# A change to a kernel

A Trainium2 kernel in raw Bass. Each change is traced through the code before it is run; then its result is given, and at the end why.

## The inputs

The reference program's inputs, by name, type and shape:

~~~text
x: float32 [8, 256, 512]
ctx_2048: float32 [8, 256, 512]
L0_xattn_Wq: float32 [512, 512]
L0_xattn_Wk: float32 [128, 512]
L0_xattn_Wv: float32 [128, 512]
L0_xattn_Wfc: float32 [512, 512]
L0_xattn_bfc: float32 [512]
L0_ffn_gate_weight: float32 [8, 512]
L0_ffn_gate_w: float32 [8, 352, 512]
L0_ffn_up_w: float32 [8, 352, 512]
L0_ffn_down_w: float32 [8, 512, 352]
L0_ffn_sh_gate_w: float32 [704, 512]
L0_ffn_sh_up_w: float32 [704, 512]
L0_ffn_sh_down_w: float32 [512, 704]
~~~

## The kernel

This version passes the check below. Parts that the changes do not touch are left out, as marked.

~~~python
from contextlib import ExitStack
import concourse.bass as bass
from concourse import mybir
F32 = mybir.dt.float32
BF16 = mybir.dt.bfloat16
I32 = mybir.dt.int32
ALU = mybir.AluOpType
ACT = mybir.ActivationFunctionType
AX = mybir.AxisListType
P = 128
D = 512
KD = D // P
BATCH, SEQ = 8, 256
T = BATCH * SEQ
TILES = T // P
HEADS, GROUPS, HD = 32, 8, 16
HPG = HEADS // GROUPS
SCALE = HD ** -0.5
EPS = 1e-5
NE, F = 8, 352
SH = 2
FT = [(0, 128), (128, 128), (256, 96)]
GU_W = KD * 2 * F
DN_W = len(FT) * D
SLOTS = 2 * T // P + NE - 1
BLOCKS, BT = 4, 512
TPB = BT // P
KQ = 1 + KD
# ... lines 29 to 32 left out
UH = HEADS // 2
UG = UH // HPG
UNITS = 2 * BATCH
FILLS = 4
VW = 32
FREE = 16
EARLY = TILES // 2
PA, PB, PC = SH * EARLY, SLOTS, SH * (TILES - EARLY)
def build(nc, x, ctxT, wqT, wkvT, wfcT, bfc, gwT, wgu, wdn, wdt, out):
# ... lines 42 to 45 left out
    v_dram = dram("v_dram", (TILES, P, GROUPS * VW))
    v_blocks = v_dram.rearrange("(n a) p c -> n p a c", a=TPB)
    neg_max = dram("neg_max", (UNITS, 3, 2 * UH, P), BF16)
# ... lines 49 to 56 left out
    out_tiles = out.rearrange("(t p) d -> t p d", p=P)
    slot_x_tiles = slot_x.rearrange("(t p) d -> t p d", p=P)
    slot_y_tiles = slot_y.rearrange("(t p) d -> t p d", p=P)
    with ExitStack() as ctx:
        def sb(name, shape, dt=F32):
            return ctx.enter_context(nc.sbuf_tensor("sb_" + name, shape, dt))
        def sem(name):
            return ctx.enter_context(nc.semaphore(name))
        bank = [ctx.enter_context(nc.psum_tensor(f"bank{i}", [P, 512], F32)) for i in range(8)]
        weights = sb("weights", [P, (NE + SH) * (GU_W + DN_W)])
        GU0, DN0 = 0, NE * GU_W
        SHGU0 = NE * (GU_W + DN_W)
        SHDN0 = SHGU0 + SH * GU_W
        def words(at, n):
            return weights[:, at:at + n]
        q_words, k_words, v_words, p_words = UH * SEQ // 2, UG * SEQ // 2, 2 * UG * VW, 2 * HPG * SEQ
        at = 0
        q_st = [words(at + s * q_words, q_words).bitcast(BF16).rearrange("p (h t) -> p h t", h=UH) for s in range(4)]
        at += 4 * q_words
        k_st = [words(at + s * k_words, k_words).bitcast(BF16).rearrange("p (g t) -> p g t", g=UG) for s in range(4)]
        at += 4 * k_words
        v_st = [words(at + s * v_words, v_words).rearrange("p (k g c) -> p k g c", k=2, g=UG) for s in range(4)]
        at += 4 * v_words
# ... lines 80 to 94 stand in the diff
        at += KD * 2 * P
        parts = [words(at + s * 768, 768).bitcast(BF16).rearrange("p (s t) -> p s t", s=3) for s in range(2)]
        at += 2 * 768
        rest = [words(at + s * BT, BT) for s in range(2)]
        at += 2 * BT
# ... lines 100 to 105 stand in the diff
        at += KD * D
        a_in = [words(at + s * D, D) for s in range(2)]
        at += 2 * D
        oT = [words(at + s * D, D).rearrange("p (k t) -> p k t", k=KD) for s in range(2)]
        at += 2 * D
        bfc_sb = words(at, D)
        at += D
        assert at == SHGU0
        assert P3_0 >= NE * GU_W
        rows = sb("rows", [P, 8 * D])
        def row(i):
            return rows[:, i * D:(i + 1) * D]
        ident = sb("ident", [P, P])
        tri = sb("tri", [P, P])
        ones = sb("ones", [P, P])
        lower = sb("lower", [P, NE, NE])
        iota_f = sb("iota_f", [P, SLOTS + 1])
        gw_sb = sb("gw_sb", [P, KD, NE])
        zero_row = sb("zero_row", [P, D])
        stats = sb("stats", [P, TPB, 6])
        mv = sb("mv", [P, TPB, 2])
        var_e = sb("var_e", [P, TPB])
        std = sb("std", [P, TPB])
        rs_a = sb("rs_a", [P, TPB])
        rs_b = sb("rs_b", [P, TPB])
        rstd = sb("rstd", [P, TPB])
        attn_u = [row(i).rearrange("p (q n) -> p q n", q=2) for i in range(2)]
        o_raw = [rows[:, 2 * D + s * SEQ:2 * D + (s + 1) * SEQ] for s in range(2)]
        mx = [rows[:, 3 * D + s * 2 * UH:3 * D + (s + 1) * 2 * UH].rearrange("p (h q) -> p h q", h=UH) for s in range(2)]
        o_rec = rows[:, 3 * D + 4 * UH:3 * D + 4 * UH + 2 * HPG].rearrange("p (q h) -> p q h", q=2)
# ... lines 136 to 141 stand in the diff
        cmp_a = rows[:, 4 * D:6 * D]
        cmp_b = rows[:, 6 * D:8 * D]
        h_sb = [sb(f"h{i}", [P, F]) for i in range(2)]
        sil = [sb(f"sil{i}", [P, F]) for i in range(2)]
        hT = [sb(f"hT{i}", [P, len(FT), P]) for i in range(2)]
        logits = sb("logits", [P, TILES, NE])
        score = sb("score", [P, TILES, NE])
        wsel = sb("wsel", [P, TILES, NE])
        sel = sb("sel", [P, TILES, NE])
        pos = sb("pos", [P, TILES, NE])
        run_a = sb("run_a", [P, TILES, NE])
        run_b = sb("run_b", [P, TILES, NE])
        t_tile = sb("t_tile", [P, 4, TILES])
        gmax = sb("gmax", [P, TILES, NE // 2])
        grank = sb("grank", [P, TILES, NE // 2])
        cnt = sb("cnt", [P, 6, NE])
        slot_e = sb("slot_e", [P, 2, SLOTS + 1])
        run_c = sb("run_c", [P, TILES])
        tile_cmp = sb("tile_cmp", [P, (SLOTS + 1) * NE])
        w1 = sb("w1", [P, TILES])
        w2 = sb("w2", [P, TILES])
        p1_i = sb("p1_i", [P, TILES], I32)
        p2_i = sb("p2_i", [P, TILES], I32)
        gu_off = sb("gu_off", [P, SLOTS + 1], I32)
        dn_off = sb("dn_off", [P, SLOTS + 1], I32)
        w_kv, w_q, w_fc, w_gate = sem("w_kv"), sem("w_q"), sem("w_fc"), sem("w_gate")
        w_shared, w_routed = sem("w_shared"), sem("w_routed")
        consts = sem("consts")
        zeroed = sem("zeroed")
        step = sem("step")
        pstep = sem("pstep")
        pool_passed, dve_passed = sem("pool_passed"), sem("dve_passed")
        x_ld = [sem(f"x_ld{s}") for s in range(2)]
        c_ld = [sem(f"c_ld{s}") for s in range(2)]
        var_done, std_done, ln_done = sem("var_done"), sem("std_done"), sem("ln_done")
        xT_ready, xT_free = sem("xT_ready"), sem("xT_free")
        kq_ready, v_ready, v_free = sem("kq_ready"), sem("v_ready"), sem("v_free")
        part1, rest_done, part3 = sem("part1"), sem("rest_done"), sem("part3")
        parts_st = [sem(f"parts_st{s}") for s in range(2)]
        v_st_dma = [sem(f"v_st_dma{s}") for s in range(2)]
# ... lines 182 to 188 stand in the diff
        st_ready, exp_done, pv_ready, pv_evac = sem("st_ready"), sem("exp_done"), sem("pv_ready"), sem("pv_evac")
        attn_done = sem("attn_done")
        attn_st = [sem(f"attn_st{s}") for s in range(2)]
        a_ld = [sem(f"a_ld{s}") for s in range(2)]
        r_ld = [sem(f"r_ld{s}") for s in range(2)]
        ota_ready, ota_evac, fc_ready, xb_done = sem("ota_ready"), sem("ota_evac"), sem("fc_ready"), sem("xb_done")
        x2_done, var2_done, std2_done, ln2_done = sem("x2_done"), sem("var2_done"), sem("std2_done"), sem("ln2_done")
        lnt_ready, lnt_evac, gate_ready, gate_evac = sem("lnt_ready"), sem("lnt_evac"), sem("gate_ready"), sem("gate_evac")
        x2_stored = [sem(f"x2_stored{s}") for s in range(2)]
        xn2_stored = [sem(f"xn2_stored{s}") for s in range(2)]
        lnt_stored = [sem(f"lnt_stored{s}") for s in range(2)]
        soft_in, soft_exp, sel_done, pre_ready, slots_done, offs_done = (
            sem("soft_in"), sem("soft_exp"), sem("sel_done"), sem("pre_ready"), sem("slots_done"), sem("offs_done"))
        sc_ld = [sem(f"sc_ld{s}") for s in range(2)]
        sc_st = [sem(f"sc_st{s}") for s in range(2)]
        sx_ld = [sem(f"sx_ld{s}") for s in range(2)]
        x2_ld = [sem(f"x2_ld{s}") for s in range(2)]
        base_st = [sem(f"base_st{s}") for s in range(2)]
        g_ready, u_ready, sil_done, h_done = sem("g_ready"), sem("u_ready"), sem("sil_done"), sem("h_done")
        ht_ready, ht_evac, dn_done, y_evac = sem("ht_ready"), sem("ht_evac"), sem("dn_done"), sem("y_evac")
        slot_ld = [sem(f"slot_ld{s}") for s in range(2)]
        xt_ready, xt_evac = sem("xt_ready"), sem("xt_evac")
# ... lines 211 to 216 left out
        YB0, YC0 = EARLY, EARLY + SLOTS
        GU_BANKS = [(0, 1), (2, 3)]
        Y_BANKS = [4, 5]
        HT_BANK, XT_BANK = 6, 7
        block = ctx.enter_context(nc.Block())
        @block.sync
        def _(sp):
            def load_block(n):
                s = n % 2
                if n >= 2:
                    sp.wait_ge(v_ready, n - 1)
                sp.dma_start(cxT[s], ctxT[n]).then_inc(c_ld[s], 16)
                if n >= 2:
                    sp.wait_ge(xT_ready, TPB * (n - 1))
                sp.dma_start(x_in[s], x_blocks[n]).then_inc(x_ld[s], 16)
            sp.dma_start(wkv_sb, wkvT).then_inc(w_kv, 16)
            load_block(0)
            sp.dma_start(wq_sb, wqT).then_inc(w_q, 16)
            load_block(1)
            def store_parts(n, l):
                sp.wait_ge(part3, KQ * n + l + 1)
                dst = k_parts if l == 0 else q_parts[:, (l - 1) * P:l * P]
# ... lines 239 to 253 stand in the diff
                        q_st[s][HD * i:HD * (i + 1)],
                        q_parts[PARTS_Q[i], half * UH * HD:(half + 1) * UH * HD, bass.ds(b * SEQ, SEQ)]
                        .rearrange("(h d) t -> d h t", d=HD)).then_inc(st_ld[s], 16)
                    sp.dma_start(
                        k_st[s][HD * i:HD * (i + 1)],
                        k_parts[PARTS_K[i], half * UG * HD:(half + 1) * UG * HD, bass.ds(b * SEQ, SEQ)]
                        .rearrange("(g d) t -> d g t", d=HD)).then_inc(st_ld[s], 16)
                for kt in range(2):
# ... lines 262 to 267 stand in the diff
                             neg_max[bass.ds(v, 1)].rearrange("o s r c -> (o s) (r c)")).then_inc(nm_in[s], 16)
            def store_attn(u, b, half, n):
# ... lines 270 to 282 stand in the diff
                sp.dma_start(words(dn, 2 * D), wdn[e]).then_inc(w_shared, 16)
                sp.dma_start(words(dn + 2 * D, D)[0:FT[2][1]], wdt[e]).then_inc(w_shared, 16)
            with sp.Fori(0, 3) as i:
                sp.dma_start(slot_x_tiles[bass.ds(i * (SLOTS // 3), SLOTS // 3)].rearrange("t p d -> p t d"),
                             zero_row[:].unsqueeze(1).broadcast_to([P, SLOTS // 3, D])).then_inc(zeroed, 16)
                for r in range(4):
                    u = i * 4 + (1 + r)
# ... lines 290 to 300 stand in the diff
                sp.dma_start(a_in[s], attn_dram[bass.ds(b, 1), s].rearrange("o p d -> (o p) d")).then_inc(a_ld[s], 16)
            def load_res_rows(b, s):
                sp.dma_start(res_in[s], x_tiles[bass.ds(b * 2 + s, 1)].rearrange("o p d -> (o p) d")).then_inc(r_ld[s], 16)
            def load_gate_up(e, s):
                half = GU_W // 2
                sp.dma_start(weights[:, bass.ds(e * GU_W + (GU0 + s * half), half)],
                             wgu[bass.ds(e, 1), :, s * half:(s + 1) * half].rearrange("o p n -> (o p) n")
                             ).then_inc(w_routed, 16)
            def tile_of(dram_tiles, t):
                return dram_tiles[bass.ds(t, 1)].rearrange("o p d -> (o p) d")
            def store_lnT(t, s):
                sp.wait_ge(lnt_evac, t + 1)
                sp.dma_start(tile_of(xnT_dram, t), lnT[s]).then_inc(lnt_stored[s], 16)
            def store_x2(t, s):
                sp.wait_ge(x2_done, t + 1)
                sp.dma_start(tile_of(x2_dram, t), x2_sb[s]).then_inc(x2_stored[s], 16)
            def store_xn2(t, s):
                sp.wait_ge(ln2_done, t + 1)
                sp.dma_start(tile_of(xn2_dram, t), xn2_sb[s]).then_inc(xn2_stored[s], 16)
            for s in range(2):
                load_attn(0, s)
                load_res_rows(0, s)
# ... lines 323 to 353 left out
            for s in range(2):
                sp.wait_ge(lnt_stored[s], FREE + 16 * TILES // 2)
                sp.wait_ge(x2_stored[s], FREE + 16 * TILES // 2)
                sp.wait_ge(xn2_stored[s], FREE + 16 * TILES // 2)
# ... lines 358 to 370 left out
            def load_down(e):
                dn = DN0 + e * DN_W
# ... lines 373 to 433 left out
        def _(pool):
# ... lines 435 to 454 left out
            def cut(n, i, s, l):
                par = (KQ * s + l) % 2
                pool.wait_ge(rest_done, KQ * n + (KQ + l + 1))
                pool.sem_inc(pool_passed, 1)
                nc.gpsimd.tensor_copy(parts[par][:, 1, :], rest[par]).then_inc(pstep, 1)
                pool.wait_ge(pstep, KQ * n + (7 + l + 1))
                nc.gpsimd.tensor_tensor(parts[par][:, 2, :], rest[par], parts[par][:, 1, :],
                                        ALU.subtract).then_inc(part3, 1)
            with pool.Fori(0, BLOCKS // 2) as i:
                for s in range(2):
                    for l in range(KQ):
                        cut(i * 2 + s, i, s, l)
            pool.wait_ge(part3, KQ * BLOCKS)
            for s in range(4):
                nc.gpsimd.memset(k_st[s][STACK:ROWS], 1.0).then_inc(kones, 1)
            pstep0 = 7 + KQ * BLOCKS
            def cut_max(v, par):
                pool.wait_ge(nm_rest_done, v + 1)
                pool.sem_inc(pool_passed, 1)
                nc.gpsimd.tensor_copy(nm[par][:, 1, :], nm_rest[par]).then_inc(pstep, 1)
                pool.wait_ge(pstep, v + (pstep0 + 1))
                nc.gpsimd.tensor_tensor(nm[par][:, 2, :], nm_rest[par], nm[par][:, 1, :],
                                        ALU.subtract).then_inc(nm_done, 1)
                pool.wait_ge(nm_done, v + 1)
                pool.sem_inc(pool_passed, 1)
                nc.gpsimd.dma_start(neg_max[bass.ds(v, 1)].rearrange("o s r c -> r (o s) c"),
                                    nm[par]).then_inc(nm_out[par], 16)
            with pool.Fori(0, UNITS // 2) as i:
# ... lines 483 to 498 left out
            for s in range(2):
                pool.wait_ge(y_st[s], FREE + 16 * ((SLOTS + 1 - s) // 2))
# ... lines 501 to 510 left out
        def _(act):
            for stored in parts_st + v_st_dma + lnt_stored:
                act.sem_inc(stored, FREE)
            act.wait_ge(consts, 2)
            def cut_first(n, i, s, l):
                par, uses = (KQ * s + l) % 2, (KQ * s + l) // 2
                act.wait_ge(kq_ready, KQ * n + (l + 1))
                act.wait_ge(parts_st[par], i * (16 * KQ) + (FREE + 16 * uses))
                nc.scalar.copy(parts[par][:, 0, :], bank[l][:]).then_inc(part1, 1)
            with act.Fori(0, BLOCKS // 2) as i:
                for s in range(2):
# ... lines 522 to 525 left out
                    act.wait_ge(v_ready, n + 1)
                    act.wait_ge(v_st_dma[s], i * 16 + FREE)
                    nc.scalar.copy(v_blk[s][:, :, :, 0:HD],
                                   bank[5][:].rearrange("p (a g c) -> p a g c", a=TPB, g=GROUPS)).then_inc(v_free, 1)
                    for a in range(TPB):
                        act.wait_ge(xT_ready, n * TPB + (a + 1))
                        nc.scalar.copy(xnT[s][:, :, a * P:(a + 1) * P],
                                       bank[6 + a % 2][:].rearrange("p (k t) -> p k t", k=KD)).then_inc(xT_free, 1)
                    act.wait_ge(v_free, n + 2)
                    act.dma_start(v_blocks[bass.ds(n, 1)].rearrange("o p a c -> (o p) a c"),
                                  v_blk[s].rearrange("p a g c -> p a (g c)")).then_inc(v_st_dma[s], 16)
                    for l in range(1, KQ):
                        cut_first(n, i, s, l)
            def attn_act(G, fill_G=True, first=False, evac=True, par=0):
                if fill_G:
                    for f in range(FILLS):
                        kt, pair = f // 2, f % 2
                        act.wait_ge(st_ready, G * FILLS + (f + 1))
                        if f == 0 and not first:
                            act.wait_ge(pv_ready, G - 1)
                        nc.scalar.activation(probs[par][:, kt, pair * 512:(pair + 1) * 512], bank[2 + f][:], ACT.Exp,
                                             scale=SCALE).then_inc(exp_done, 1)
                if evac:
                    act.wait_ge(pv_ready, G)
                    if not first:
                        act.wait_ge(ot_ready, G - 2)
                    nc.scalar.copy(o_raw[1 - par], bank[6][:, 0:SEQ]).then_inc(pv_evac, 1)
            for G in range(UG):
                attn_act(G, first=(G < 3), evac=(G > 0), par=G % 2)
            with act.Fori(0, 3) as i:
                for r in range(4 * UG):
                    attn_act(i * (4 * UG) + (UG + r), par=r % 2)
            with act.Fori(0, 3) as i:
                for j in range(UG):
                    attn_act(i * UG + (13 * UG + j), par=j % 2)
            attn_act(UNITS * UG, fill_G=False, par=0)
            def ot_evac(t, s):
                act.wait_ge(ota_ready, t + 1)
                nc.scalar.copy(oT[s], bank[s][:].rearrange("p (k t) -> p k t", k=KD)).then_inc(ota_evac, 1)
            def lnt_out(t, s, stored):
                act.wait_ge(lnt_ready, t + 1)
                act.wait_ge(lnt_stored[s], stored * 16 + FREE)
                nc.scalar.copy(lnT[s], bank[4 + s][:]).then_inc(lnt_evac, 1)
            def gate_out(t, s):
                act.wait_ge(gate_ready, t + 1)
                nc.scalar.copy(logits[:, bass.ds(t, 1), :], bank[6 + s][:, 0:NE].unsqueeze(1)).then_inc(gate_evac, 1)
            def std2(t):
                act.wait_ge(var2_done, t + 1)
                nc.scalar.activation(std[:, 0:1], var_e[:, 0:1], ACT.Sqrt).then_inc(std2_done, 1)
            ot_evac(0, 0)
            for t in range(2):
                ot_evac(t + 1, (t + 1) % 2)
                std2(t)
# ... lines 579 to 595 left out
            def silu(w, par):
                act.wait_ge(g_ready, w + 1)
                if not (isinstance(w, int) and w < 2):
                    act.wait_ge(h_done, w - 1)
                nc.scalar.activation(sil[par][:], bank[GU_BANKS[par][0]][:, 0:F], ACT.Silu).then_inc(sil_done, 1)
            def ht_out(w, par):
                act.wait_ge(ht_ready, w + 1)
                if not (isinstance(w, int) and w < 2):
                    act.wait_ge(dn_done, w - 1)
                nc.scalar.copy(hT[par][:, 0:2, :], bank[HT_BANK][:, 0:2 * P].rearrange("p (j t) -> p j t", j=2))
                nc.scalar.copy(hT[par][0:FT[2][1], 2, :], bank[HT_BANK][0:FT[2][1], 2 * P:3 * P]).then_inc(ht_evac, 1)
# ... lines 607 to 616 left out
            assert TOTAL % 2 == 1
            ht_out(TOTAL - 1, 0)
        @block.tensor
        def _(pe):
            pe.wait_ge(consts, 2)
            pe.wait_ge(w_kv, 16)
            def project(l, n, lhs, rhs_):
                if not (isinstance(n, int) and n == 0):
                    pe.wait_ge(rest_done, n * KQ + (l + 1))
                for k in range(KD):
                    mm = nc.tensor.matmul(bank[l][:], lhs(k), rhs_[:, k, :], start=(k == 0), stop=(k == KD - 1))
                mm.then_inc(kq_ready, 1)
            with pe.Fori(0, BLOCKS // 2) as i:
                for s in range(2):
# ... lines 631 to 634 left out
                    for a in range(TPB):
                        for k in range(KD):
                            mm = nc.tensor.matmul(bank[5][:, a * P:(a + 1) * P], cxT[s][:, k, a * P:(a + 1) * P],
                                                  wkv_sb[:, k, P:2 * P], start=(k == 0), stop=(k == KD - 1))
                    mm.then_inc(v_ready, 1)
                    for a in range(TPB):
                        pe.wait_ge(ln_done, n * TPB + (a + 1))
                        pe.wait_ge(xT_free, n * TPB + (a + 1))
                        for k in range(KD):
                            tr = nc.tensor.transpose(bank[6 + a % 2][:, k * P:(k + 1) * P],
                                                     x_in[s][:, a, k * P:(k + 1) * P], ident[:])
                        tr.then_inc(xT_ready, 1)
                    pe.wait_ge(w_q, 16)
                    pe.wait_ge(xT_free, n * TPB + (2 + TPB))
                    for m in range(KD):
                        project(1 + m, n, lambda k: wq_sb[:, k, m * P:(m + 1) * P], xnT[s])
            pe.wait_ge(rest_done, KQ * (BLOCKS + 1))
            pe.wait_ge(xT_free, TILES + 2)
            pe.wait_ge(v_free, BLOCKS + 1)
            pe.wait_ge(kones, 4)
            def max_fill(v, s, j, f, first=False):
                qt, pair = f // 2, f % 2
                if not (first and j == 0 and f < 2):
                    pe.wait_ge(max_done, v * (FILLS * UG) + (FILLS * j + f - 1))
                for c in range(2):
                    mm = nc.tensor.matmul(bank[f % 2][:, c * SEQ:(c + 1) * SEQ],
# ... lines 661 to 670 stand in the diff
                if not first:
                    pe.wait_ge(exp_done, G * FILLS + (f + 1 - FILLS))
                nc.tensor.matmul(bank[2 + f][:], k_st[s][0:ROWS, j, kt * P:(kt + 1) * P],
                                 q_st[s][0:ROWS, HPG * j + 2 * pair:HPG * j + 2 * pair + 2, :]
                                 .rearrange("p h t -> p (h t)"), start=True, stop=True).then_inc(st_ready, 1)
            def pv_part(G, s, j, f):
# ... lines 677 to 701 stand in the diff
                for j in range(UG):
                    G = u * UG + j
                    for f in range(FILLS):
# ... lines 705 to 737 stand in the diff
                pe.wait_ge(a_ld[s], n * 16 + 16)
                if not (isinstance(t, int) and t < 2):
                    pe.wait_ge(ota_evac, t - 1)
                for k in range(KD):
                    tr = nc.tensor.transpose(bank[s][:, k * P:(k + 1) * P], a_in[s][:, k * P:(k + 1) * P], ident[:])
                tr.then_inc(ota_ready, 1)
            def out_project(t, s):
                pe.wait_ge(ota_evac, t + 1)
                if not (isinstance(t, int) and t < 2):
                    pe.wait_ge(x2_done, t - 1)
                for k in range(KD):
                    mm = nc.tensor.matmul(bank[2 + s][:], oT[s][:, k, :], wfc_sb[:, k, :],
                                          start=(k == 0), stop=(k == KD - 1))
                mm.then_inc(fc_ready, 1)
            def ln_transpose(t, s):
                pe.wait_ge(ln2_done, t + 1)
                if not (isinstance(t, int) and t < 2):
                    pe.wait_ge(lnt_evac, t - 1)
                for k in range(KD):
                    tr = nc.tensor.transpose(bank[4 + s][:, k * P:(k + 1) * P], xn2_sb[s][:, k * P:(k + 1) * P],
                                             ident[:])
                tr.then_inc(lnt_ready, 1)
            def gate(t, s):
                pe.wait_ge(lnt_evac, t + 1)
                if not (isinstance(t, int) and t < 2):
                    pe.wait_ge(gate_evac, t - 1)
                for k in range(KD):
                    mm = nc.tensor.matmul(bank[6 + s][:, 0:NE], lnT[s][:, k * P:(k + 1) * P], gw_sb[:, k, :],
                                          start=(k == 0), stop=(k == KD - 1))
                mm.then_inc(gate_ready, 1)
# ... lines 768 to 793 left out
            pe.wait_ge(w_shared, 16 * 3 * SH)
            def gate_up(w, par, x_T, gu):
                if not (isinstance(w, int) and w < 2):
                    pe.wait_ge(h_done, w - 1)
                for which, ready in ((0, g_ready), (1, u_ready)):
                    for k in range(KD):
                        mm = nc.tensor.matmul(bank[GU_BANKS[par][which]][:, 0:F], x_T[:, k * P:(k + 1) * P],
                                              gu(k, which), start=(k == 0), stop=(k == KD - 1))
                    mm.then_inc(ready, 1)
            def down(w, par, n, ypar, dn, begin=True, end=True):
# ... lines 804 to 809 left out
                if begin and not (isinstance(n, int) and n < 2):
                    pe.wait_ge(y_evac, n - 1)
                for j, (f0, fs) in enumerate(FT):
                    mm = nc.tensor.matmul(bank[Y_BANKS[ypar]][:], hT[par][0:fs, j, :], dn(j, fs),
                                          start=(begin and j == 0), stop=(end and j == len(FT) - 1))
                mm.then_inc(dn_done, 1)
            def shared_gu(c):
                return lambda k, which: words(SHGU0 + c * GU_W + (2 * k + which) * F, F)
            def shared_dn(c):
                return lambda j, fs: words(SHDN0 + c * DN_W + j * D, D)[0:fs]
            def routed_gu(m):
                off = pe.value_load(gu_off[0:1, bass.ds(m, 1)], min_val=0, max_val=(NE - 1) * GU_W)
                return lambda k, which: weights[:, bass.ds(off + (GU0 + (2 * k + which) * F), F)]
            def routed_dn(m):
                off = pe.value_load(dn_off[0:1, bass.ds(m, 1)], min_val=0, max_val=(NE - 1) * DN_W)
# ... lines 825 to 850 left out
            def slot_transpose(m, s, n):
                pe.wait_ge(slot_ld[s], n * 16 + 16)
                if not (isinstance(m, int) and m == 0):
# ... lines 854 to 903 left out
        def _(dve):
            def chain(start):
                count = [0]
                def link(ins, relay=False):
# ... lines 908 to 910 left out
                    if relay:
                        dve.sem_inc(dve_passed, 1)
# ... lines 913 to 921 left out
            dve.sem_inc(xT_free, 2)
            dve.sem_inc(rest_done, KQ)
            dve.sem_inc(v_free, 1)
            for stored in attn_st + x2_stored + xn2_stored + y_st:
                dve.sem_inc(stored, FREE)
            LN_STEPS = 7
            with dve.Fori(0, BLOCKS // 2) as i:
                for s in range(2):
# ... lines 930 to 933 left out
                        st = nc.vector.bn_stats(stats[:, a, :], x_in[s][:, a, :])
                    link(st, relay=True)
                    for a in range(TPB):
                        st = nc.vector.bn_aggr(mv[:, a, :], stats[:, a, :])
                    link(st)
                    nc.vector.tensor_scalar(var_e[:], mv[:, :, 1], EPS, None, ALU.add).then_inc(var_done, 1)
                    dve.wait_ge(std_done, n + 1)
                    newton(link, TPB)
                    for a in range(TPB):
                        nc.vector.tensor_scalar(x_in[s][:, a, :], x_in[s][:, a, :], mv[:, a, 0:1], rstd[:, a:a + 1],
                                                ALU.subtract, ALU.mult).then_inc(ln_done, 1)
                    for l in range(KQ):
                        par = (KQ * s + l) % 2
                        dve.wait_ge(part1, n * KQ + (l + 1))
                        nc.vector.tensor_tensor(rest[par], bank[l][:], parts[par][:, 0, :],
                                                ALU.subtract).then_inc(rest_done, 1)
            links = BLOCKS * LN_STEPS
            def reduce(v, par, j, f):
                qt, pair = f // 2, f % 2
                dve.wait_ge(max_ready, v * (FILLS * UG) + (FILLS * j + f + 1))
                nc.vector.tensor_reduce(mx[par][:, HPG * j + 2 * pair:HPG * j + 2 * pair + 2, qt:qt + 1],
                                        bank[f % 2][:].rearrange("p (c k) -> p c k", c=2), AX.X,
# ... lines 956 to 969 stand in the diff
                    dve.wait_ge(attn_st[half], b * 16 + FREE)
                src = bank[7][:, 0:2 * P].rearrange("p (q h c) -> p q h c", q=2, c=VW)
                nc.vector.reciprocal(o_rec, src[:, :, :, HD]).then_inc(rec_done, 1)
                dve.wait_ge(rec_done, G + 1)
                nc.vector.tensor_tensor(
# ... lines 975 to 1007 stand in the diff
                dve.wait_ge(fc_ready, t + 1)
                dve.wait_ge(xb_done, t + 1)
                dve.wait_ge(x2_stored[s], n * 16 + FREE)
                nc.vector.tensor_tensor(x2_sb[s], bank[2 + s][:], res_in[s], ALU.add).then_inc(x2_done, 1)
                dve.wait_ge(x2_done, t + 1)
                link(nc.vector.bn_stats(stats[:, 0, :], x2_sb[s]), relay=True)
                link(nc.vector.bn_aggr(mv[:, 0, :], stats[:, 0, :]))
                nc.vector.tensor_scalar(var_e[:, 0:1], mv[:, 0, 1:2], EPS, None, ALU.add).then_inc(var2_done, 1)
                dve.wait_ge(std2_done, t + 1)
                newton(link, 1)
                dve.wait_ge(xn2_stored[s], n * 16 + FREE)
                nc.vector.tensor_scalar(xn2_sb[s], x2_sb[s], mv[:, 0, 0:1], rstd[:, 0:1],
                                        ALU.subtract, ALU.mult).then_inc(ln2_done, 1)
            with dve.Fori(0, TILES // 2) as i:
                for s in range(2):
                    residual_norm(i * 2 + s, s, i)
            link = route_link = chain(links + 7 * TILES)
            def bc(ap, axis, n):
                shape = list(ap.shape)
                return ap.unsqueeze(axis).broadcast_to(shape[:axis] + [n] + shape[axis:])
            def hidden(w, par):
                dve.wait_ge(u_ready, w + 1)
                dve.wait_ge(sil_done, w + 1)
                if not (isinstance(w, int) and w < 2):
# ... lines 1032 to 1051 left out
            def choose():
                for s in range(2):
                    dve.wait_ge(xn2_stored[s], FREE + 16 * TILES // 2)
                    dve.wait_ge(lnt_stored[s], FREE + 16 * TILES // 2)
# ... lines 1056 to 1065 left out
            def place():
# ... lines 1067 to 1106 left out
                nc.vector.tensor_scalar(gu_off[:], slot_e[:, 0, :], float(GU_W), None, ALU.mult)
                nc.vector.tensor_scalar(dn_off[:], slot_e[:, 0, :], float(DN_W), None, ALU.mult).then_inc(offs_done, 1)
# ... lines 1109 to 1129 left out
            def slot_result(m, s, n):
                dve.wait_ge(dn_done, m + (B0 + 1))
                dve.wait_ge(y_st[s], n * 16 + FREE)
# ... lines 1133 to 1188 left out
def _inputs(x, ctx, Wq, Wk, Wv, Wfc, bfc, gate, gate_w, up_w, down_w, sh_gate, sh_up, sh_down):
# ... lines 1190 to 1192 left out
    ctxT = np.ascontiguousarray(ctx.reshape(T, D).T.reshape(KD, P, BLOCKS, BT).transpose(2, 1, 0, 3))
    gates = np.concatenate([gate_w, sh_gate.reshape(SH, F, D)])
    ups = np.concatenate([up_w, sh_up.reshape(SH, F, D)])
    gu = np.stack([gates, ups], 1)
    gu = gu.reshape(NE + SH, 2, F, KD, P).transpose(0, 4, 3, 1, 2).reshape(NE + SH, P, GU_W)
    downs = np.concatenate([down_w, sh_down.reshape(D, SH, F).transpose(1, 0, 2)]).transpose(0, 2, 1)
    dn = downs[:, 0:2 * P].reshape(NE + SH, 2, P, D).transpose(0, 2, 1, 3).reshape(NE + SH, P, 2 * D)
# ... lines 1200 to 1206 left out
def kernel(x, ctx_2048, L0_xattn_Wq, L0_xattn_Wk, L0_xattn_Wv, L0_xattn_Wfc, L0_xattn_bfc, L0_ffn_gate_weight,
# ... lines 1208 to 1220 left out
    return got.results[0]["out"].reshape(BATCH, SEQ, D)
~~~

## The check

Each version is built for the chip and then run in the instruction-level simulator with its race detector on. The run must end, and the outputs must be finite and agree with the reference within bounds. A version can fail by a data race, a semaphore race, a deadlock, NaN or inf, wrong values, a read of memory that it has not written, or a refusal by the build. The simulator fills memory that was never written with NaN and refuses most reads of bytes that still belong to an earlier tile.

## Change 1, to the kernel above

~~~diff
--- before.py
+++ after.py
@@ -80,15 +80,12 @@
         probs = [words(at + s * p_words, p_words).rearrange("p (k n) -> p k n", k=2) for s in range(2)]
         at += 2 * p_words
         p2_end = at
-        at = 0
         x_in = [words(at + s * TPB * D, TPB * D).rearrange("p (a d) -> p a d", a=TPB) for s in range(2)]
         at += 2 * TPB * D
         xnT = [words(at + s * KD * BT, KD * BT).rearrange("p (k t) -> p k t", k=KD) for s in range(2)]
         at += 2 * KD * BT
         cxT = [words(at + s * KD * BT, KD * BT).rearrange("p (k t) -> p k t", k=KD) for s in range(2)]
         at += 2 * KD * BT
-        assert at <= p2_end
-        at = p2_end
         wq_sb = words(at, KD * D).rearrange("p (k n) -> p k n", k=KD)
         at += KD * D
         wkv_sb = words(at, KD * 2 * P).rearrange("p (k n) -> p k n", k=KD)
@@ -100,6 +97,7 @@
         v_blk = [words(at + s * TPB * GROUPS * VW, TPB * GROUPS * VW)
                  .rearrange("p (a g c) -> p a g c", a=TPB, g=GROUPS) for s in range(2)]
         at += 2 * TPB * GROUPS * VW
+        assert at <= SHGU0 + SH * (GU_W + DN_W)
         at = SHGU0 - (KD * D + 4 * D + D)
         P3_0 = at
         wfc_sb = words(at, KD * D).rearrange("p (k n) -> p k n", k=KD)
@@ -136,6 +134,7 @@
         nm = [rows[0:2 * UH, 4 * D + s * 192:4 * D + (s + 1) * 192].bitcast(BF16)
               .rearrange("p (s t) -> p s t", s=3) for s in range(2)]
         nm_rest = [rows[0:2 * UH, 5 * D + s * P:5 * D + (s + 1) * P] for s in range(2)]
+        MXT = 2 * P
         res_in, x2_sb, xn2_sb = [row(0), row(1)], [row(2), row(3)], [row(4), row(5)]
         lnT = [row(6), row(7)]
         tok_in, xT, mid, late = [row(0), row(1)], [row(2), row(3)], [row(4), row(5)], [row(6), row(7)]
@@ -182,7 +181,7 @@
         st_ld = [sem(f"st_ld{s}") for s in range(4)]
         kones = sem("kones")
         max_ready, max_done, mxt_ready = sem("max_ready"), sem("max_done"), sem("mxt_ready")
-        ot_used, ot_ready = sem("ot_used"), sem("ot_ready")
+        ot_ready = sem("ot_ready")
         nm_first, nm_rest_done, nm_done, rec_done = sem("nm_first"), sem("nm_rest_done"), sem("nm_done"), sem("rec_done")
         nm_out = [sem(f"nm_out{s}") for s in range(2)]
         nm_in = [sem(f"nm_in{s}") for s in range(4)]
@@ -239,15 +238,6 @@
                 par = (KQ * n + l) % 2
                 sp.dma_start(dst[:, :, n * BT:(n + 1) * BT].rearrange("s p t -> p s t"),
                              parts[par]).then_inc(parts_st[par], 16)
-            for n in range(BLOCKS):
-                if n + 2 < BLOCKS:
-                    load_block(n + 2)
-                for l in range(KQ):
-                    store_parts(n, l)
-            for s in range(2):
-                sp.wait_ge(parts_st[s], FREE + 16 * BLOCKS * KQ // 2)
-                sp.wait_ge(v_st_dma[s], FREE + 16 * BLOCKS // 2)
-            sp.wait_ge(kq_ready, KQ * BLOCKS)
             def load_unit(b, half, s):
                 for i in range(len(PARTS_Q)):
                     sp.dma_start(
@@ -262,6 +252,22 @@
                     sp.dma_start(v_st[s][:, kt, :, :].rearrange("p g c -> p (g c)"),
                                  v_dram[bass.ds(b * 2 + kt, 1), :, half * UG * VW:(half + 1) * UG * VW]
                                  .rearrange("o p c -> (o p) c")).then_inc(st_ld[s], 16)
+            for n in range(BLOCKS):
+                if n + 2 < BLOCKS:
+                    load_block(n + 2)
+                if n == 2:
+                    sp.wait_ge(parts_st[0], FREE + 16 * ((KQ + 1) // 2))
+                    sp.wait_ge(parts_st[1], FREE + 16 * (KQ // 2))
+                    sp.wait_ge(v_st_dma[0], FREE + 16)
+                for l in range(KQ):
+                    store_parts(n, l)
+                    if n >= 2 and l in (1, 3):
+                        u = 2 * (n - 2) + l // 2
+                        load_unit(u // 2, u % 2, u)
+            for s in range(2):
+                sp.wait_ge(parts_st[s], FREE + 16 * BLOCKS * KQ // 2)
+                sp.wait_ge(v_st_dma[s], FREE + 16 * BLOCKS // 2)
+            sp.wait_ge(kq_ready, KQ * BLOCKS)
             def neg_max_rows(v, s, par, n):
                 sp.wait_ge(nm_out[par], 16 * (n + 1))
                 sp.dma_start(q_st[s][STACK:ROWS].rearrange("p h t -> p (h t)"),
@@ -270,13 +276,11 @@
                 sp.wait_ge(attn_done, UG * (u + 1))
                 sp.dma_start(attn_dram[bass.ds(b, 1), :, :, half * UG * HPG * HD:(half + 1) * UG * HPG * HD]
                              .rearrange("o q p c -> p (o q) c"), attn_u[half]).then_inc(attn_st[half], 16)
-            for u in range(4):
-                load_unit(u // 2, u % 2, u % 4)
             sp.dma_start(wfc_sb, wfcT).then_inc(w_fc, 16)
             sp.dma_start(bfc_sb, bfc.partition_broadcast(P)).then_inc(w_fc, 16)
             sp.dma_start(gw_sb[:], gwT).then_inc(w_gate, 16)
-            for v in range(3):
-                neg_max_rows(v, v % 4, v % 2, v // 2)
+            for v in range(2):
+                neg_max_rows(v, v, v, 0)
             for e in range(NE, NE + SH):
                 gu, dn = SHGU0 + (e - NE) * GU_W, SHDN0 + (e - NE) * DN_W
                 sp.dma_start(words(gu, GU_W), wgu[e]).then_inc(w_shared, 16)
@@ -290,11 +294,11 @@
                     sp.wait_ge(pv_ready, u * UG)
                     load_unit(i * 2 + (4 + r) // 2, r % 2, r % 4)
                     store_attn(i * 4 + r, i * 2 + r // 2, r % 2, None)
-                    neg_max_rows(i * 4 + (3 + r), (3 + r) % 4, (3 + r) % 2, i * 2 + (3 + r) // 2)
+                    neg_max_rows(i * 4 + (2 + r), (2 + r) % 4, (2 + r) % 2, i * 2 + (2 + r) // 2)
             for u in range(12, 16):
                 store_attn(u, u // 2, u % 2, None)
-                if u == 12:
-                    neg_max_rows(15, 3, 1, 7)
+                if u < 14:
+                    neg_max_rows(u + 2, (u + 2) % 4, u % 2, 7)
             for s in range(2):
                 sp.wait_ge(attn_st[s], FREE + 16 * BATCH)
             def load_attn(b, s):
@@ -661,10 +665,13 @@
                                           q_st[s][0:STACK, HPG * j + 2 * pair + c, qt * P:(qt + 1) * P],
                                           k_st[s][0:STACK, j, :], start=True, stop=True)
                 mm.then_inc(max_ready, 1)
-            def max_transpose(v, par, uses):
+            def max_transpose(v, par):
                 pe.wait_ge(max_done, v * (FILLS * UG) + FILLS * UG)
-                pe.wait_ge(ot_used, uses)
-                nc.tensor.transpose(bank[7][0:2 * UH, 0:P], mx[par].rearrange("p h q -> p (h q)"),
+                if not (isinstance(v, int) and v < 2):
+                    pe.wait_ge(attn_done, v * UG - 6)
+                elif v == 1:
+                    pe.wait_ge(nm_rest_done, 1)
+                nc.tensor.transpose(bank[7][0:2 * UH, MXT:MXT + P], mx[par].rearrange("p h q -> p (h q)"),
                                     ident[:]).then_inc(mxt_ready, 1)
             def score_fill(G, s, j, f, first=False):
                 kt, pair = f // 2, f % 2
@@ -677,25 +684,28 @@
                 kt = f // 2
                 if f == 0:
                     pe.wait_ge(exp_done, G * FILLS + FILLS)
-                    pe.wait_ge(pv_evac, G)
+                    if not (isinstance(G, int) and G == 0):
+                        pe.wait_ge(pv_evac, G)
                 for c in (2 * (f % 2), 2 * (f % 2) + 1):
                     mm = nc.tensor.matmul(bank[6][VW * c:VW * (c + 1), 0:SEQ], v_st[s][:, kt, j, :],
                                           probs[j % 2][:, kt, c * SEQ:(c + 1) * SEQ],
                                           start=(kt == 0), stop=(kt == 1), tile_position=(0, VW * c))
                 if f == FILLS - 1:
                     mm.then_inc(pv_ready, 1)
-            def attn_transpose(G, par, uses):
+            def attn_transpose(G, par, unit=None):
                 pe.wait_ge(pv_evac, G + 1)
-                pe.wait_ge(ot_used, uses)
+                if not (isinstance(G, int) and G == 0):
+                    pe.wait_ge(attn_done, G)
+                if unit is not None:
+                    pe.wait_ge(nm_rest_done, unit + 1)
                 for qt in range(2):
                     tr = nc.tensor.transpose(bank[7][:, qt * P:(qt + 1) * P], o_raw[par][:, qt * P:(qt + 1) * P],
                                              ident[:])
                 tr.then_inc(ot_ready, 1)
             def unit_ready(v, s, n):
                 pe.wait_ge(st_ld[s], (n + 1) * (16 * (2 * len(PARTS_Q) + 2)))
-            def attn_step(u, s, n, has_max=True, first=False, uses0=None):
+            def attn_step(u, s, n, has_max=True, first=False, last=False):
                 sv = (s + 2) % 4
-                uses0 = u * 5 if uses0 is None else uses0
                 if has_max:
                     unit_ready(u + 2, sv, n + (s + 2) // 4)
                 pe.wait_ge(nm_in[s], (n + 1) * 16)
@@ -705,33 +715,33 @@
                         if has_max:
                             max_fill(u + 2, sv, j, f)
                         score_fill(G, s, j, f, first=(first and j == 0))
-                        if j > 0:
-                            pv_part(G - 1, s, j - 1, f)
-                        elif not first:
-                            pv_part(G - 1, (s - 1) % 4, UG - 1, f)
-                        if f == 2 and not (first and j < 2):
-                            attn_transpose(G - 2, j % 2, uses0 + j)
-                if has_max:
-                    max_transpose(u + 2, s % 2, uses0 + 4)
+                        if f in (1, 2) and not (first and j == 0):
+                            for quarter in (2 * f - 2, 2 * f - 1):
+                                pv_part(G - 1, s if j > 0 else (s - 1) % 4, (j - 1) % UG, quarter)
+                        if j == 0 and f == 1 and not last:
+                            max_transpose(u + 1, (s + 1) % 2)
+                        if f == 3 and not (first and j < 2):
+                            attn_transpose(G - 2, j % 2, unit=(u + 1 if j == 0 and not last else None))
             for v in range(2):
                 unit_ready(v, v, 0)
                 for j in range(UG):
                     for f in range(FILLS):
                         max_fill(v, v, j, f, first=(v == 0))
-                max_transpose(v, v, v)
+                        if v == 1 and j == 0 and f == 1:
+                            max_transpose(0, 0)
             attn_step(0, 0, 0, first=True)
             with pe.Fori(0, 3) as i:
                 for r in range(4):
                     attn_step(i * 4 + (1 + r), (1 + r) % 4, i + (1 + r) // 4)
             attn_step(13, 1, 3)
             attn_step(14, 2, 3, has_max=False)
-            attn_step(15, 3, 3, has_max=False, uses0=74)
+            attn_step(15, 3, 3, has_max=False, last=True)
             LAST = UNITS * UG - 1
             for f in range(FILLS):
                 pv_part(LAST, 3, UG - 1, f)
-            attn_transpose(LAST - 1, 0, LAST - 1 + UNITS)
-            attn_transpose(LAST, 1, LAST + UNITS)
-            pe.wait_ge(ot_used, LAST + 1 + UNITS)
+            attn_transpose(LAST - 1, 0)
+            attn_transpose(LAST, 1)
+            pe.wait_ge(attn_done, LAST + 1)
             pe.wait_ge(w_fc, 16)
             pe.wait_ge(w_gate, 16)
             def ot_transpose(t, s, n):
@@ -956,14 +966,13 @@
                                         ALU.max).then_inc(max_done, 1)
             def neg_max_part(v, par, n):
                 dve.wait_ge(mxt_ready, v + 1)
-                dve.wait_ge(nm_out[par], n * 16)
-                nc.vector.tensor_scalar(nm[par][:, 0, :], bank[7][0:2 * UH, 0:P], -1.0, None,
+                if not (isinstance(n, int) and n == 0):
+                    dve.wait_ge(nm_out[par], n * 16)
+                nc.vector.tensor_scalar(nm[par][:, 0, :], bank[7][0:2 * UH, MXT:MXT + P], -1.0, None,
                                         ALU.mult).then_inc(nm_first, 1)
                 dve.wait_ge(nm_first, v + 1)
-                nc.vector.scalar_tensor_tensor(nm_rest[par], bank[7][0:2 * UH, 0:P], -1.0, nm[par][:, 0, :],
+                nc.vector.scalar_tensor_tensor(nm_rest[par], bank[7][0:2 * UH, MXT:MXT + P], -1.0, nm[par][:, 0, :],
                                                ALU.mult, ALU.subtract).then_inc(nm_rest_done, 1)
-                dve.wait_ge(nm_rest_done, v + 1)
-                dve.sem_inc(ot_used, 1)
             def normalise(G, half, b, j):
                 dve.wait_ge(ot_ready, G + 1)
                 if j == 0:
@@ -975,33 +984,32 @@
                     attn_u[half][:, :, j * HPG * HD:(j + 1) * HPG * HD].rearrange("p q (h d) -> p q h d", d=HD),
                     src[:, :, :, 0:HD], o_rec.unsqueeze(3).broadcast_to([P, 2, HPG, HD]),
                     ALU.mult).then_inc(attn_done, 1)
-                dve.wait_ge(attn_done, G + 1)
-                dve.sem_inc(ot_used, 1)
-            def attn_step(u, par, n, has_max=True, first=False):
+            def attn_step(u, par, n, has_max=True, first=False, last=False):
                 for j in range(UG):
                     for f in range(FILLS):
                         if has_max:
                             reduce(u + 2, par, j, f)
-                    if not (first and j < 2):
-                        if j < 2:
-                            normalise(u * UG + (j - 2), 1 - par, n - 1 + par, j + 2)
-                        else:
-                            normalise(u * UG + (j - 2), par, n, j - 2)
-                if has_max:
-                    neg_max_part(u + 2, par, n + 1)
+                        if f == 0 and not (first and j < 3):
+                            if j < 3:
+                                normalise(u * UG + (j - 3), 1 - par, n - 1 + par, j + 1)
+                            else:
+                                normalise(u * UG, par, n, 0)
+                        if j == 0 and f == 2 and not last:
+                            neg_max_part(u + 1, 1 - par, n + par)
             for v in range(2):
                 for j in range(UG):
                     for f in range(FILLS):
                         reduce(v, v, j, f)
-                neg_max_part(v, v, 0)
+                        if v == 1 and j == 0 and f == 1:
+                            neg_max_part(0, 0, 0)
             attn_step(0, 0, 0, first=True)
             with dve.Fori(0, 3) as i:
                 for r in range(4):
                     attn_step(i * 4 + (1 + r), (1 + r) % 2, i * 2 + (1 + r) // 2)
             attn_step(13, 1, 6)
             attn_step(14, 0, 7, has_max=False)
-            attn_step(15, 1, 7, has_max=False)
-            for G in (UNITS * UG - 2, UNITS * UG - 1):
+            attn_step(15, 1, 7, has_max=False, last=True)
+            for G in range(UNITS * UG - 3, UNITS * UG):
                 normalise(G, 1, 7, G % UG)
             def residual_norm(t, s, n):
                 link = chain(t * 7 + links)
~~~

### Trace

1. Hunks in order.
   - Layout: `x_in`, `xnT`, `cxT` start at `p2_end` instead of word 0; a new assert.
   - `MXT = 2 * P` puts the max transpose in bank 7 columns 256..383.
   - `ot_used` goes.
   - SP: `load_unit` for units 0..3 moves into the block loop at n=2,3 behind three new waits; `neg_max_rows` is shifted by one unit.
   - PE: `max_transpose` runs one step later; `pv_part` is issued in quarters at f=1,2; `attn_transpose` is at f=3; the waits use `attn_done` and `nm_rest_done`.
   - DVE: `normalise` lags three groups, `neg_max_part(u + 1)` is at j=0 f=2, and two self-waits go.

2. Layout in words. q 8192, k 2048, v 1024, probs 4096 give `p2_end` 15360. `x_in` ends at 19456, `xnT` 23552, `cxT` 27648, `wq_sb` 29696, `wkv_sb` 30720, `parts` 32256, `rest` 33280, `v_blk` 35328. SHGU0 is 8*4352 = 34816 and the assert bound is 43520, so the build assertion holds. P3_0 = 34816 - 4608 = 30208.

3. New overlaps. Does `wfc_sb` (30208..32256) hit `wkv_sb` and `parts` while they are live? SP first waits for all `parts_st`, both `v_st_dma` and `kq_ready` 20. The store completions imply `part3`, hence the Pool reads; `kq_ready` 20 follows all V matmuls on PE. `a_in` (32256..33280) lies on `rest`, covered by `part3`. `oT`, `bfc_sb` and the first shared weights lie on `v_blk`, covered by `v_st_dma`; ACT writes `oT` only after `ota_ready`, behind those waits. Closed.

4. Early unit loads. u = 2*(n-2)+l//2 gives 0,1 at n=2 and 2,3 at n=3, so batches 0 and 1, tokens 0..511, all of block 0. Block 0 stores use par 0 for l=0,2,4 and par 1 for l=1,3. The waits are 16+48 = 64 and 16+32 = 48. Can block 1 stores fill the count early? ACT's `cut_first` waits `FREE + 16 * uses` before refilling that parity, so the fourth par 0 store cannot be issued before the third has landed. For V, `v_st_dma[0]` >= 32 means block 0; ACT waits for the same value before touching `v_blk[0]` for block 2. The destinations, words 0..11264, no longer hold phase 1 data. Later stores write other DRAM columns. No race here.

5. Bank 7, prefix and unit 0. `max_transpose(0, 0)` comes at v=1, j=0, f=1; `max_done` >= 16 can be met, and phase 1 use is ended by `xT_free`. DVE runs `neg_max_part(0)` after its v=1 f=1 reduce. `max_transpose(1)` in step 0 waits `nm_rest_done` >= 1. Does `attn_transpose(0)`, at step 0 j=2 f=3 with `unit` None, collide with DVE reading columns 256..383 for v=1? The preceding `max_fill(2, ..., 2, 3)` waits `max_done` >= 32+8+3-1 = 42. That is the DVE reduce at j=2 f=1, behind `neg_max_part(1)` at j=0 f=2 on DVE's queue, which the Trainium skill's PSUM page calls strict FIFO; its VectorE page describes the pipe emptying before the next operation. Ordered.

6. Bank 7, middle step u=5. The last transpose in step 4 is G=17. In step 5, `max_transpose(6)` waits `attn_done` >= 18, exactly `normalise(17)`, which DVE runs at j=0 f=0 after one reduce whose fill PE already issued. `attn_transpose(18)` at f=3 waits `attn_done` >= 18 and `nm_rest_done` >= 7, exactly v=6. DVE needs `max_fill` f=2, issued earlier. At j=1, `attn_transpose(19)` waits `attn_done` 19, produced by DVE at j=1 f=0. Neither a bank conflict nor a cycle. The skill's bank x quadrant rule covers disjoint columns too, and these waits cover the whole bank.

7. Last steps. Step 14: `max_transpose(15)` waits 54 = 4*14-2, and `attn_transpose(54)` waits `nm_rest_done` 16. Step 15 has `last=True`, so no further max. DVE normalises 60 at j=3, then 61, 62, 63; PE's final transposes wait 62 and 63, then PE waits 64. ACT's last evacuation needs `ot_ready` >= 62, supplied by transpose 61 at j=3. It terminates.

8. PV quarters. Quarters 0,1 at f=1 are kt 0 and quarters 2,3 at f=2 are kt 1; start and stop flags follow kt, and each c is its own quadrant. For j=0, `(j - 1) % UG` = 3 and slot `(s - 1) % 4`, correct. Quarter 0 waits `exp_done` 4G (all of group G-1) and `pv_evac` G-1. Could ACT block it? `attn_act(G-1)` finishes on PV(G-2), issued a group earlier. `probs` reuse waits `pv_ready` >= G-1; at G=2 the evacuation in `attn_act(1)` already waited for 1.

9. Removed DVE waits. Can the next `reciprocal` overwrite `o_rec` while the multiply reads it? `normalise(G+1)` waits `ot_ready` G+2, and that transpose waited `attn_done` >= G+1. Covered, including 61..63. `mx[par]` is rewritten in step u+1 after `neg_max_part(u+1)` waited `mxt_ready`. `nm` and `nm_rest` reuse waits `nm_out` at n*16: v=2 gives n = 0+1 = 1, v=3 gives 1, v=15 gives 7. DVE's phase 3 writes to `rows` follow PE's wait for 64 through `fc_ready`.

10. Indices and SP cycle. `normalise` with 1-par and n-1+par: u=5 gives half 0, b = 2, matching unit 4. SP loop: `neg_max_rows` covers v=2..13, the tail 14 and 15. `neg_max_rows(u+2)` follows `store_attn(u)`, which needs DVE step u+1 j=2; step u+2 alone needs that row. Loading unit 4 waits `pv_ready` 4, reached in step 1, before step 2 needs it. `normalise` j=0 of unit u needs `store_attn(u-2)`, issued during step u-1. Slot v%4 was last read by unit v-4, finished by the `pv_ready` wait.

11. Operands: the new PSUM slices are fp32 columns 256..383 on partitions 0..31, one PSUM input per DVE instruction, inside bank 7. Legal. Left-out lines that might still name `ot_used` are not judged.

12. No fault was found. The riskiest access is the shared use of bank 7 by the delayed max transpose and the attention transposes. It is closed by `pe.wait_ge(attn_done, v * UG - 6)` and `pe.wait_ge(nm_rest_done, unit + 1)`, and in step 0 by the `max_done` wait in `max_fill`. The forecast is a pass, with residual risk in how strictly the detector treats that indirect step 0 order.

Verdict before the run: it passes the check (chance of passing: 84 in 100).

### Result

The version passed the check.

## Why change 1 passed

A near version failed with a data race:

~~~text
PsumBankConflict: PSUM bank conflict (core 0): PE WRITE(bank6) and the earlier Activation READ(bank6) both use PSUM bank 6, partitions 0-31, and nothing orders them: the earlier instruction is Activation instruction #57 and engine PE is only synchronized with Activation instructions through #56.
Prior Instruction I-1439 : ACT TensorCopy wait:S[pv_ready]>=1 out=[dt.float32@sb_rows_set+1024:[[4096, 128], [1, 256]]] in=[dt.float32@bank6_set:[[512, 128], [1, 256]]]  update:S[pv_evac]++1
[cut]
~~~

From that version to this one (the hunks that bear on the fault; 4 others are left out):

~~~diff
--- before.py
+++ after.py
@@ -554,5 +554,5 @@
                     if not first:
                         act.wait_ge(ot_ready, G - 2)
-                    nc.scalar.copy(o_raw[1 - par], bank[6][:, (1 - par) * SEQ:(2 - par) * SEQ]).then_inc(pv_evac, 1)
+                    nc.scalar.copy(o_raw[1 - par], bank[6][:, 0:SEQ]).then_inc(pv_evac, 1)
             for G in range(UG):
                 attn_act(G, first=(G < 3), evac=(G > 0), par=G % 2)
@@ -683,16 +685,18 @@
                 if f == 0:
                     pe.wait_ge(exp_done, G * FILLS + FILLS)
-                    if not (isinstance(G, int) and G < 2):
-                        pe.wait_ge(pv_evac, G - 1)
+                    if not (isinstance(G, int) and G == 0):
+                        pe.wait_ge(pv_evac, G)
                 for c in (2 * (f % 2), 2 * (f % 2) + 1):
-                    mm = nc.tensor.matmul(bank[6][VW * c:VW * (c + 1), (j % 2) * SEQ:(j % 2 + 1) * SEQ], v_st[s][:, kt, j, :],
+                    mm = nc.tensor.matmul(bank[6][VW * c:VW * (c + 1), 0:SEQ], v_st[s][:, kt, j, :],
                                           probs[j % 2][:, kt, c * SEQ:(c + 1) * SEQ],
                                           start=(kt == 0), stop=(kt == 1), tile_position=(0, VW * c))
                 if f == FILLS - 1:
                     mm.then_inc(pv_ready, 1)
-            def attn_transpose(G, par):
+            def attn_transpose(G, par, unit=None):
                 pe.wait_ge(pv_evac, G + 1)
                 if not (isinstance(G, int) and G == 0):
                     pe.wait_ge(attn_done, G)
+                if unit is not None:
+                    pe.wait_ge(nm_rest_done, unit + 1)
                 for qt in range(2):
                     tr = nc.tensor.transpose(bank[7][:, qt * P:(qt + 1) * P], o_raw[par][:, qt * P:(qt + 1) * P],
~~~

The easiest place to break is bank 6, where PE writes each PV group and ACT copies it out. In the near version `pv_part` put groups in alternate halves with `(j % 2) * SEQ`, and waited `pv_evac` only from G = 2, for G - 1. PV(1) therefore waited `exp_done` 8 and nothing about the evacuation of PV(0).

The message fits. The ACT read has `wait:S[pv_ready]>=1` and starts at column 0, so it is the copy of PV(0) in `attn_act(1)`. PE is synchronised only through ACT #56, which is likely the last exponential of group 1. The PE write is not named; it is likely the first quadrant of PV(1), at columns 256 to 511.

The deciding rule is in the Trainium skill's PSUM page: two engines collide per bank and 32-partition quadrant, even on disjoint columns. The message likewise names only the bank and partitions 0-31 as shared. Separate halves do not help.

The passing version has `pe.wait_ge(pv_evac, G)` before quarter 0 for every G except 0, so PV(1) waits for the copy of PV(0). With one group in the bank at a time, both sides use columns `0:SEQ`. Bank 7 is kept apart by the `attn_done` and `nm_rest_done` waits and, for v = 1 in step 0, by the `max_done` wait in `max_fill`.

On a chip. No chip run of this version is shown, and a pass in the simulator leaves that open.

The trace in hindsight. The forecast was right. Recounting confirms the layout ending at 35328, the waits of 64 and 48, `max_done` 42 in step 0, `attn_done` 18 for v = 6 and 54 for v = 15. Steps 5 to 7 decided bank 7. Step 8 cites `pv_evac` G-1 for PV(G-1), which is the wait that protects bank 6, but it tests it only for blocking and never says it keeps PE's write off ACT's read. Step 12 names bank 7 as the riskiest access, while the near run broke on bank 6. The pass settles the doubt about the detector accepting the indirect order in step 0. Left-out lines that might name `ot_used` gave no refusal.

To carry over. When a PSUM hand-off between PE and ACT is rescheduled or double-buffered, check that each PE write waits for the previous read of the same bank and quadrant, including the first groups exempted by an `isinstance` test; different columns of one bank give no protection.
